# A change to a kernel

A Trainium2 kernel in Tile for eight cores. Each change is traced through the code before it is run; then its result is given, and at the end why.

## The inputs

The reference program's inputs, by name, type and shape, before any split over the cores:

~~~text
x: bfloat16 [2708, 512]
adj: bfloat16 [2708, 2708]
L0_gnn_W: bfloat16 [512, 512]
L0_gnn_b: bfloat16 [512]
L2_gnn_W_sa: bfloat16 [512, 512]
L2_gnn_a_sa: bfloat16 [1, 1024]
L2_gnn_W_gcnb: bfloat16 [512, 512]
L2_gnn_b_gcnb: bfloat16 [512]
L2_gnn_Wa: bfloat16 [1, 1024]
L2_gnn_ba: bfloat16 [1]
L2_gnn_Wb: bfloat16 [1, 1024]
L2_gnn_bb: bfloat16 [1]
L3_gnn_weight: bfloat16 [512, 512]
~~~

## The kernel

This version passes the check below.

~~~python
import math
from concourse import bass, mybir
from concourse.kernels.custom_comms.operand import DstId, remote_transfer
from concourse.libnrt import PhysicalAddress, get_dma_mask_from_physical, logical_to_physical_core_id
BF = mybir.dt.bfloat16
F16 = mybir.dt.float16
F32 = mybir.dt.float32
A = mybir.AluOpType
AF = mybir.ActivationFunctionType
N = 2708
D = 512
NT = 22
OWN = 339
ROWS = [(0, 128), (128, 128), (256, 83)]
PIECES = [(0, 8), (8, 16), (16, 22)]
E_SHIFT = 64.0
def kt(t):
    return 128 if t < 16 else 112 if t < NT - 1 else 100
def k0(t):
    return 128 * t if t < 16 else 2048 + 112 * (t - 16)
def input_shard_spec():
    return {}
def kernel(tc, ins, outs):
    nc = tc.nc
    x, adj, out = ins["x"], ins["adj"], outs[0]
    groups = [list(range(8))]
    from contextlib import ExitStack
    with ExitStack() as es:
        cpool = es.enter_context(tc.sbuf_pool(name="const", bufs=1))
        wk = es.enter_context(tc.sbuf_pool(name="work", bufs=2))
        pp = es.enter_context(tc.psum_pool(name="ps", bufs=8))
        def const(shape, dt, name):
            return cpool.tile(shape, dt, name=name)
        def bank(dt=F32):
            return pp.tile([128, 512 if dt == F32 else 1024], dt, name="bank", tag="bank")
        yg = cpool.tile([128, NT, D], F16, name="yg", tag="yg")
        x1g = cpool.tile([128, NT, D], F16, name="x1g", tag="x1g")
        x2g = const([128, NT, D], F16, "x2g")
        bag = const([128, NT, D], BF, "bag")
        srg = const([128, NT], F32, "srg")
        ces = ExitStack()
        cc = ces.enter_context(
            tc.collective(
                replica_groups=groups,
                shared_outs=[yg[:], x1g[:], x2g[:], bag[:], srg[:]],
                sems=15,
            )
        )
        sem_i = [0]
        E = mybir.EngineType
        es.enter_context(tc.manual_schedule(engines={E.PE, E.DVE, E.Activation, E.Pool, E.SP}))
        def gather(dst, src, p, width):
            nonlocal cc
            sem = cc.sems[sem_i[0]]
            sem_i[0] += 1
            t0, t1 = PIECES[p]
            q, m = (16, 128) if p < 2 else (14, 84)
            d = dst[: 8 * q, t0:t1, :] if width > 1 else dst[: 8 * q, t0:t1]
            pat = "R (c q) f -> S (q R) c f" if width > 1 else "R (c q) f -> S (q R) (c f)"
            inc = cc.remote_dma_broadcast_einops(d, src[:m], remote_sem=sem, repeat=pat, sizes={"q": q})
            cc.wait_inc(sem, inc, acquire=[d])
        warm = const([128, 1], F32, "warm")
        w0n = cpool.tile([128, 4, D], BF, name="w0n", tag="wn")
        nc.scalar.dma_start(out=w0n[:], in_=ins["L0_gnn_W"][:].rearrange("(t p) f -> p t f", p=128))
        pid = nc.sync.partition_id()
        pid = nc.s_assert_within(nc.sync.snap(pid), 0, 7)
        lrow = nc.s_assert_within(nc.sync.snap(pid - (pid // 4) * 4 + 2704), 2704, 2707)
        av = adj[0:2704, :].rearrange("(m r) f -> r m f", r=8)
        xv = x[0:2704, :].rearrange("(m r) f -> r m f", r=8)
        natall = cpool.tile([128, 3, N], BF, name="natall", tag="nat")
        nat = [natall[:, i, :] for i in range(3)]
        xo = [cpool.tile([128, D], BF, name=f"xo{i}", tag=f"xo{i}") for i in range(3)]
        for i, (o, n) in enumerate(ROWS):
            m = min(n, 338 - o)
            if i < 2:
                nc.sync.dma_start(out=xo[i][:m], in_=xv[bass.ds(pid, 1), o : o + m, :])
            if i == 1:
                nc.sync.dma_start(out=xo[2][:82], in_=xv[bass.ds(pid, 1), 256:338, :])
                nc.sync.dma_start(out=xo[2][82:83], in_=x[bass.ds(lrow, 1), :])
            nc.sync.dma_start(out=nat[i][:m], in_=av[bass.ds(pid, 1), o : o + m, :])
            if m < n:
                nc.sync.dma_start(out=nat[i][m:n], in_=adj[bass.ds(lrow, 1), :])
        nc.vector.memset(warm[:], 0.0)
        nc.scalar.activation(warm[:], warm[:], AF.Sqrt)
        identb = const([128, 128], BF, "identb")
        nc.gpsimd.memset(identb[:], 0.0)
        nc.gpsimd.affine_select(
            out=identb[:], in_=identb[:], pattern=[[-1, 128]], compare_op=A.not_equal, fill=1.0, base=0,
            channel_multiplier=1,
        )
        identh = const([128, 128], F16, "identh")
        nc.gpsimd.tensor_copy(identh[:], identb[:])
        onesh = const([128, 128], F16, "onesh")
        nc.vector.memset(onesh[:], 1.0)
        ones16 = const([128, 1], F16, "ones16")
        nc.vector.memset(ones16[:], 16.0)
        eps = const([128, 1], F32, "eps")
        nc.vector.memset(eps[:], 1e-5)
        nhalf = const([128, 1], F32, "nhalf")
        nc.gpsimd.memset(nhalf[:], -0.5)
        nc.vector.memset(srg[:], 0.0)
        adjT = const([128, NT, OWN], BF, "adjT")
        nc.gpsimd.memset(adjT[96:128, 16:22, :], 0.0)
        def last_rows(w, rhs, between):
            o, n = ROWS[2]
            sT = wk.tile([128, 4, 83], F16, name="sT", tag="sT", bufs=1)
            def turn(f):
                nc.tensor.transpose(tr[:n, f * 128 : f * 128 + 128], sT[:, f, :], identh[:])
            for f in range(4):
                av = bank()
                for t in range(NT):
                    k = kt(t)
                    nc.tensor.matmul(
                        av[:, :n], rhs[:k, t, f * 128 : f * 128 + 128], w[:k, t, o : o + n],
                        start=t == 0, stop=t == NT - 1,
                    )
                nc.scalar.copy(sT[:, f, :], av[:, :n])
            between()
            tr = bank(F16)
            for f in range(4):
                turn(f)
            return tr
        def zt():
            return wk.tile([128, D], F32, name="z", tag="z", bufs=4)
        def small(name, w=1):
            return wk.tile([128, w], F32, name=name, tag=name, bufs=4)
        def rpow(dst, src):
            nc.gpsimd.tensor_tensor(dst, src, nhalf[: src.shape[0]], A.pow)
        def w3_half(h):
            pb = bank(BF)
            for k in range(2):
                f = 2 * h + k
                for o in range(4):
                    c = k * 512 + o * 128
                    nc.tensor.transpose(pb[:, c : c + 128], w3n[:, o, f * 128 : f * 128 + 128], identb[:])
            return pb
        pbw = bank()
        for _ in range(7):
            nc.tensor.matmul(
                pbw[:], onesh[:], onesh[:].unsqueeze(1).broadcast_to([128, 4, 128]), start=True, stop=True
            )
        w0t = cpool.tile([128, 4, D], BF, name="w0t", tag="wt")
        incT = const([128, NT, OWN], F16, "incT")
        scr = incT[:, 0:8, :].rearrange("p a b -> p (a b)")[:, 0:N]
        rs3 = const([128, 3], F32, "rs3")
        d3 = const([128, 3], F32, "d3")
        c3 = const([128, 3], F32, "c3")
        nc.vector.memset(c3[:], 1.0)
        nc.vector.memset(rs3[:], 1.0)
        dd = [d3[:, i : i + 1] for i in range(3)]
        ys = [cpool.tile([128, D], F16, name=f"ys{i}", tag=f"ys{i}") for i in range(3)]
        nc.gpsimd.memset(ys[2][64:96], 0.0)
        xT = cpool.tile([128, 4, OWN], BF, name="xT", tag="xT")
        act_copy, dve_copy = nc.scalar.copy, nc.vector.tensor_copy
        def nat_transposes(i, a, b, eng):
            o, n = ROWS[i]
            pb = bank(BF)
            for t in range(a, b):
                k = kt(t)
                c = (t - a) * 128
                nc.tensor.transpose(pb[:k, c : c + n], nat[i][:n, k0(t) : k0(t) + k], identb[:n, :n])
            pv = pb[:].rearrange("p (a b) -> p a b", a=8)
            if b < NT:
                eng(adjT[:, a:b, o : o + n], pv[:, : b - a, :n])
            else:
                eng(adjT[:112, a : b - 1, o : o + n], pv[:112, : b - 1 - a, :n])
                eng(adjT[:100, b - 1, o : o + n], pv[:100, b - 1 - a, :n])
        def count(i):
            n = ROWS[i][1]
            nc.vector.tensor_scalar(scr[:n], nat[i][:n], 0.0, 0.0, A.is_gt, A.add, accum_out=c3[:n, i : i + 1])
        rsa = const([128, 1], F32, "rsa")
        def row_sum(i):
            n = ROWS[i][1]
            h = 1120 if i == 0 else 0
            if h:
                nc.scalar.activation(scr[:n, :h], nat[i][:n, :h], AF.Copy, accum_out=rsa[:n])
            nc.vector.tensor_scalar(
                scr[:n, h:], nat[i][:n, h:], 1.0, 1.0, A.mult, A.add, accum_out=rs3[:n, i : i + 1]
            )
            if h:
                nc.vector.tensor_tensor(rs3[:n, i : i + 1], rs3[:n, i : i + 1], rsa[:n], A.add)
            rpow(dd[i][:n], rs3[:n, i : i + 1])
        def x_transposes(i, eng):
            o, n = ROWS[i]
            pb = bank(BF)
            for f in range(4):
                nc.tensor.transpose(pb[:, f * 128 : f * 128 + n], xo[i][:n, f * 128 : f * 128 + 128], identb[:n, :n])
            eng(xT[:, :, o : o + n], pb[:, 0:512].rearrange("p (a b) -> p a b", a=4)[:, :, 0:n])
        yacc = [None] * 3
        def y_matmul(i):
            o, n = ROWS[i]
            yacc[i] = bank()
            for f in range(4):
                nc.tensor.matmul(yacc[i][:n], xT[:, f, o : o + n], w0t[:, f, :], start=f == 0, stop=f == 3)
        def y_out(i):
            n = ROWS[i][1]
            nc.scalar.activation(ys[i][:n], yacc[i][:n], AF.Identity, scale=dd[i][:n])
            gather(yg, ys[i], i, D)
        for h, eng in ((0, dve_copy), (1, dve_copy)):
            pb = bank(BF)
            for k in range(2):
                f = 2 * h + k
                for o in range(4):
                    c = k * 512 + o * 128
                    nc.tensor.transpose(pb[:, c : c + 128], w0n[:, o, f * 128 : f * 128 + 128], identb[:])
            eng(w0t[:, 2 * h : 2 * h + 2, :], pb[:].rearrange("p (a b) -> p a b", a=2))
        x_transposes(0, act_copy)
        y_matmul(0)
        row_sum(0)
        x_transposes(1, dve_copy)
        x_transposes(2, dve_copy)
        y_out(0)
        b0b = const([128, D], BF, "b0b")
        junk = const([1, 16], F16, "junk")
        nc.sync.dma_start(out=junk[:, 0:8], in_=ys[0][0:1, 0:8])
        nc.sync.dma_start(out=b0b[:], in_=ins["L0_gnn_b"][:].unsqueeze(0).broadcast_to([128, D]))
        nat_transposes(0, 0, 8, act_copy)
        row_sum(1)
        nat_transposes(0, 8, 16, dve_copy)
        y_matmul(1)
        nat_transposes(0, 16, 22, act_copy)
        y_out(1)
        nat_transposes(1, 0, 8, dve_copy)
        y_matmul(2)
        row_sum(2)
        nat_transposes(1, 8, 16, act_copy)
        nat_transposes(1, 16, 22, dve_copy)
        y_out(2)
        acc0 = [bank() for _ in range(2)] + [None]
        def rows_t(acc, w, rhs, i, ts):
            o, n = ROWS[i]
            for t in ts:
                k = kt(t)
                nc.tensor.matmul(acc[:n], w[:k, t, o : o + n], rhs[:k, t, :], start=t == 0, stop=t == NT - 1)
        def part_rows(acc, w, rhs, i, p):
            rows_t(acc, w, rhs, i, range(*PIECES[p]))
        part_rows(acc0[0], adjT, yg, 0, 0)
        nat_transposes(2, 0, 8, act_copy)
        count(0)
        count(1)
        nat_transposes(2, 8, 16, dve_copy)
        nat_transposes(2, 16, 22, act_copy)
        part_rows(acc0[1], adjT, yg, 1, 0)
        nc.sync.dma_start(out=junk[:, 8:16], in_=ys[2][0:1, 0:8])
        alb = const([128, 2, D], BF, "alb")
        nc.sync.dma_start(
            out=alb[:],
            in_=ins["L2_gnn_a_sa"][:].rearrange("a (k f) -> a k f", k=2).broadcast_to([128, 2, D]),
        )
        wsa = const([128, 4, D], BF, "wsa")
        nc.sync.dma_start(out=wsa[:], in_=ins["L2_gnn_W_sa"][:].rearrange("(t p) f -> p t f", p=128))
        wg = const([128, 4, D], BF, "wg")
        nc.sync.dma_start(out=wg[:], in_=ins["L2_gnn_W_gcnb"][:].rearrange("(t p) f -> p t f", p=128))
        w3n = cpool.tile([128, 4, D], BF, name="w3n", tag="wn")
        nc.sync.dma_start(out=w3n[:], in_=ins["L3_gnn_weight"][:].rearrange("(t p) f -> p t f", p=128))
        wab1 = const([128, 4, 2], BF, "wab1")
        wab2 = const([128, 2, D], BF, "wab2")
        bab = const([128, 2], BF, "bab")
        bgb = const([128, D], BF, "bgb")
        nc.sync.dma_start(out=bgb[:], in_=ins["L2_gnn_b_gcnb"][:].unsqueeze(0).broadcast_to([128, D]))
        for k, (w, b) in enumerate([("L2_gnn_Wa", "L2_gnn_ba"), ("L2_gnn_Wb", "L2_gnn_bb")]):
            with nc.allow_non_contiguous_dma(reason="small weight column"):
                nc.sync.dma_start(
                    out=wab1[:, :, k], in_=ins[w][0, 0:D].rearrange("(t p) -> p t", p=128)
                )
            nc.sync.dma_start(out=wab2[:, k, :], in_=ins[w][:, D : 2 * D].broadcast_to([128, D]))
            nc.sync.dma_start(out=bab[:, k : k + 1], in_=ins[b][:].unsqueeze(0).broadcast_to([128, 1]))
        def stats(z, n):
            st = small("st", 6)
            mv = small("mv", 2)
            nc.vector.bn_stats(st[:n], z[:n])
            nc.vector.bn_aggr(mv[:n], st[:n])
            return mv
        def std_of(mv, n):
            sd = small("sd")
            nc.scalar.activation(sd[:n], mv[:n, 1:2], AF.Sqrt, bias=eps[:n])
            return sd
        def rstd_of(mv, n):
            ve = small("ve")
            rs = small("rs")
            nc.vector.tensor_scalar(ve[:n], mv[:n, 1:2], 1e-5, None, A.add)
            rpow(rs[:n], ve[:n])
            return rs
        part_rows(acc0[0], adjT, yg, 0, 1)
        rows_t(acc0[0], adjT, yg, 0, range(16, 19))
        h3 = const([128, 3], F32, "h3")
        id3 = const([128, 3], F32, "id3")
        ideg = [id3[:, i : i + 1] for i in range(3)]
        hb = const([128, OWN], F16, "hb")
        pre = [cpool.tile([128, D], F32, name=f"pre{i}", tag=f"pre{i}") for i in range(3)]
        def pre_row(i):
            n = ROWS[i][1]
            nc.gpsimd.tensor_tensor(pre[i][:n], xo[i][:n], b0b[:n], A.add)
        def pre_row2(i):
            n = ROWS[i][1]
            dy = zt()
            nc.scalar.activation(dy[:n], ys[i][:n], AF.Identity, scale=dd[i][:n])
            nc.gpsimd.tensor_tensor(pre[i][:n], pre[i][:n], dy[:n], A.add)
        def inc_mask(a, b):
            s = (slice(None), slice(a, b), slice(None))
            nc.vector.tensor_scalar(incT[s], adjT[s], 0.0, None, A.is_gt)
        def inc_mul(a, b):
            s = (slice(None), slice(a, b), slice(None))
            nc.vector.tensor_tensor(
                incT[s], incT[s], hb[:].unsqueeze(1).broadcast_to([128, b - a, OWN]), A.mult
            )
        def inc_add(a, b, eng=nc.vector):
            s = (slice(None), slice(a, b), slice(None))
            eng.tensor_tensor(incT[s], incT[s], adjT[s], A.add)
        count(2)
        for i in range(3):
            pre_row(i)
        pre_row2(0)
        cm = const([128, 3], F32, "cm")
        nc.vector.tensor_scalar(cm[:], c3[:], 1e-24, None, A.max)
        nc.gpsimd.tensor_tensor(h3[:], cm[:], nhalf[:].broadcast_to([128, 3]), A.pow)
        pre_row2(1)
        pre_row2(2)
        inc_mask(0, 8)
        hc = const([128, 3], F32, "hc")
        nc.vector.tensor_scalar(hc[:], h3[:], 60000.0, None, A.min)
        pbh = bank()
        for i, (o, n) in enumerate(ROWS):
            dg = wk.tile([128, 128], F16, name="dgh", tag="dgh", bufs=8)
            nc.vector.tensor_scalar(dg[:n, :n], identb[:n, :n], hc[:n, i : i + 1], None, A.mult)
            nc.tensor.matmul(pbh[:, o : o + n], onesh[:n, :], dg[:n, :n], start=True, stop=True)
        rows_t(acc0[0], adjT, yg, 0, range(19, 22))
        nc.scalar.copy(hb[:], pbh[:, :OWN])
        inc_mask(8, 22)
        x1 = [cpool.tile([128, D], F16, name=f"x1_{i}", tag=f"x1_{i}") for i in range(3)]
        nc.gpsimd.memset(x1[2][64:96], 0.0)
        vcol = const([128, 4, 2], F32, "vcol")
        vb = const([128, 2, D], F16, "vb")
        def v_product(j):
            k, f = 1 - j // 4, j % 4
            pr = wk.tile([128, D], F32, name="vprod", tag="vprod", bufs=2)
            nc.gpsimd.tensor_tensor(pr[:], wsa[:, f, :], alb[:, k, :], A.mult)
            nc.scalar.activation(pr[:], pr[:], AF.Copy, accum_out=vcol[:, f, k : k + 1])
        def l0_end(i, fill, vs=()):
            n = ROWS[i][1]
            z = zt()
            nc.vector.scalar_tensor_tensor(z[:n], acc0[i][:n, :D], dd[i][:n], pre[i][:n], A.mult, A.add)
            mv = stats(z, n)
            sd = std_of(mv, n)
            for v in vs:
                v_product(v)
            fill()
            rs = small("rs")
            nc.vector.reciprocal(rs[:n], sd[:n])
            nc.vector.tensor_scalar(x1[i][:n], z[:n], mv[:n, 0:1], rs[:n], A.subtract, A.mult)
            gather(x1g, x1[i], i, D)
        inc_mul(0, 4)
        v_product(0)
        l0_end(0, lambda: inc_mul(4, 7), (1, 2))
        inc_mul(7, 8)
        inc_add(0, 4)
        part_rows(acc0[1], adjT, yg, 1, 1)
        part_rows(acc0[1], adjT, yg, 1, 2)
        v_product(3)
        l0_end(1, lambda: inc_add(4, 7), (4, 5))
        inc_add(7, 8)
        inc_mul(8, 16)
        for t in range(12, 16):
            inc_add(t, t + 1, nc.gpsimd)
        acc1 = [bank() for _ in range(2)] + [None]
        acc0[2] = last_rows(adjT, yg, lambda: rows_t(acc1[0], incT, x1g, 0, range(0, 4)))
        rows_t(acc1[0], incT, x1g, 0, range(4, 8))
        part_rows(acc1[1], incT, x1g, 1, 0)
        vdiag = {}
        def v_diag(k):
            for f in range(4):
                dg = wk.tile([128, 128], F16, name="dgh", tag="dgh", bufs=8)
                nc.gpsimd.tensor_tensor(dg[:], identb[:], vcol[:, f, k : k + 1].broadcast_to([128, 128]), A.mult)
                vdiag[k, f] = dg
        l0_end(2, lambda: inc_add(8, 12))
        part_rows(acc1[0], incT, x1g, 0, 1)
        rows_t(acc1[1], incT, x1g, 1, range(8, 12))
        v_product(6)
        v_product(7)
        inc_mul(16, 22)
        inc_add(16, 22)
        v_diag(1)
        v_diag(0)
        dg1 = const([128, 3], F32, "dg1")
        nc.vector.tensor_tensor(dg1[:], c3[:], h3[:], A.mult)
        nc.vector.scalar_tensor_tensor(dg1[:], rs3[:], -1.0, dg1[:], A.add, A.add)
        nc.vector.reciprocal(id3[:], dg1[:])
        scr2 = const([128, D], F16, "scr2")
        x2 = [const([128, D], F16, f"x2_{i}") for i in range(3)]
        sl = [const([128, 1], F32, f"sl{i}") for i in range(3)]
        sr = [const([128, 1], F32, f"sr{i}") for i in range(3)]
        nc.gpsimd.memset(x2[2][64:96], 0.0)
        nc.gpsimd.memset(sr[2][64:96], 0.0)
        slb = const([128, OWN], F16, "slb")
        cl = const([128, 3], F32, "cl")
        nc.gpsimd.memset(cl[:], 1.0)
        xd = [const([128, 2], F32, f"xd{i}") for i in range(3)]
        def dot(i, row, dst):
            n = ROWS[i][1]
            nc.vector.scalar_tensor_tensor(scr2[:n], x2[i][:n], 1.0, row[:n], A.mult, A.mult, accum_out=dst)
        diag = {}
        def sl_slow(i):
            n = ROWS[i][1]
            pr = wk.tile([128, D], F32, name="vprod", tag="vprod", bufs=2)
            nc.gpsimd.tensor_tensor(pr[:n], x2[i][:n], vb[:n, 0, :], A.mult)
            nc.scalar.activation(pr[:n], pr[:n], AF.Copy, accum_out=sl[i][:n])
        def sl_diag(i, eng):
            n = ROWS[i][1]
            dg = wk.tile([128, 128], F16, name="dgs", tag="dgs", bufs=3)
            eng.tensor_tensor(dg[:n, :n], identb[:n, :n], sl[i][:n].broadcast_to([n, n]), A.mult)
            diag[i] = dg
        def sr_dot(i):
            n = ROWS[i][1]
            dot(i, vb[:, 1, :], sr[i][:n])
        def l1_end(i, fill=None):
            n = ROWS[i][1]
            z = zt()
            nc.vector.scalar_tensor_tensor(z[:n], acc1[i][:n, :D], ideg[i][:n], x1[i][:n], A.mult, A.add)
            mv = stats(z, n)
            sd = std_of(mv, n)
            if fill:
                fill()
            rs = small("rs")
            nc.vector.reciprocal(rs[:n], sd[:n])
            nc.vector.tensor_scalar(x2[i][:n], z[:n], mv[:n, 0:1], rs[:n], A.subtract, A.mult)
            gather(x2g, x2[i], i, D)
        def l1_xd(i, k):
            n = ROWS[i][1]
            xdr = small("xdr")
            dot(i, wab2[:, k, :], xdr[:n])
            nc.vector.tensor_scalar(xd[i][:n, k : k + 1], xdr[:n], bab[:n, k : k + 1], 0.5, A.add, A.mult)
        mnz = cpool.tile([128, NT, OWN], F16, name="mnz", tag="nat")
        def mnz_part(a, b):
            nc.vector.tensor_scalar(mnz[:, a:b, :], adjT[:, a:b, :], 0.0, None, A.not_equal)
        mnz_part(0, 22)
        part_rows(acc1[0], incT, x1g, 0, 2)
        rows_t(acc1[1], incT, x1g, 1, range(12, 16))
        for k in (1, 0):
            pb = bank()
            for f in range(4):
                nc.tensor.matmul(pb[:, f * 128 : f * 128 + 128], onesh[:], vdiag[k, f][:], start=True, stop=True)
            nc.scalar.copy(vb[:, k, :], pb[:])
        l1_end(0)
        part_rows(acc1[1], incT, x1g, 1, 2)
        l1_end(1, lambda: sr_dot(0))
        gather(srg, sr[0], 0, 1)
        gacc = [bank() for _ in range(4)]
        GT = cpool.tile([128, 4, OWN], F16, name="GT", tag="GT")
        def g_part(f, p):
            g_t(f, range(*PIECES[p]))
        def g_t(f, ts):
            for t in ts:
                k = kt(t)
                nc.tensor.matmul(
                    gacc[f][:, :OWN], x2g[:k, t, f * 128 : f * 128 + 128], adjT[:k, t, :],
                    start=t == 0, stop=t == NT - 1,
                )
        acc1[2] = last_rows(incT, x1g, lambda: g_t(0, range(0, 3)))
        g_t(0, range(3, 8))
        for f in range(1, 3):
            g_part(f, 0)
        g_t(3, range(0, 4))
        sl_slow(0)
        def fill2():
            sl_slow(1)
            sr_dot(1)
        l1_end(2, fill2)
        dot(2, vb[:, 0, :], sl[2][:83])
        sl_diag(2, nc.vector)
        sl_diag(0, nc.gpsimd)
        sl_diag(1, nc.gpsimd)
        gather(srg, sr[1], 1, 1)
        sr_dot(2)
        gather(srg, sr[2], 2, 1)
        nc.scalar.activation(warm[:], warm[:], AF.Exp)
        pbs = bank()
        def sl_row(i):
            o, n = ROWS[i]
            nc.tensor.matmul(pbs[:, o : o + n], onesh[:n, :], diag[i][:n, :n], start=True, stop=True)
        for i in range(3):
            sl_row(i)
        nc.scalar.copy(slb[:], pbs[:, :OWN])
        g_t(3, range(4, 8))
        eT = incT
        srs = const([128, NT], F32, "srs")
        es2 = const([128, 2, OWN], F32, "es2")
        def e_shift(p):
            a, b = PIECES[p]
            nc.vector.tensor_scalar(srs[:, a:b], srg[:, a:b], -0.01, math.log(E_SHIFT), A.mult, A.add)
        def e_pair(t0):
            k = kt(t0)
            for t in (t0, t0 + 1):
                u = wk.tile([128, OWN], F16, name="u", tag="u", bufs=6)
                nc.vector.tensor_scalar(u[:k], slb[:k], srg[:k, t : t + 1], 0.0, A.add, A.max)
                nc.scalar.activation(eT[:k, t, :], u[:k], AF.Exp, bias=srs[:k, t : t + 1], scale=-0.99)
        def e_mask(t0):
            k = kt(t0)
            s = (slice(0, k), slice(t0, t0 + 2), slice(None))
            nc.vector.tensor_tensor(eT[s], eT[s], mnz[s], A.mult)
            if t0 == 0:
                nc.gpsimd.tensor_copy(es2[:], eT[s])
            else:
                nc.gpsimd.tensor_tensor(es2[:k], es2[:k], eT[s], A.add)
        def gt_out(f):
            nc.vector.tensor_copy(GT[:, f, :], gacc[f][:, :OWN])
        e_shift(0)
        e_pair(0)
        e_pair(2)
        e_mask(0)
        e_pair(4)
        e_mask(2)
        e_pair(6)
        e_mask(4)
        for f in range(4):
            g_part(f, 1)
        e_shift(1)
        e_pair(8)
        e_mask(6)
        e_pair(10)
        e_mask(8)
        e_pair(12)
        e_mask(10)
        e_pair(14)
        for f in range(4):
            g_part(f, 2)
        e_shift(2)
        gt_out(0)
        e_pair(16)
        gt_out(1)
        e_pair(18)
        e_mask(12)
        gt_out(2)
        gt_out(3)
        e_pair(20)
        e_mask(14)
        e_mask(16)
        e_mask(18)
        e_mask(20)
        bwt = cpool.tile([128, 4, D], BF, name="bwt", tag="wt")
        tb = [cpool.tile([128, D], F32, name=f"tb{i}", tag=f"pre{i}") for i in range(3)]
        aa = const([128, 2, 3], F32, "aa")
        ET = cpool.tile([128, 4, OWN], F16, name="ET", tag="xT")
        x3 = [cpool.tile([128, D], F16, name=f"x3_{i}", tag=f"ys{i}") for i in range(3)]
        bas = [cpool.tile([128, D], BF, name=f"bas{i}", tag=f"x1_{i}") for i in range(3)]
        nc.gpsimd.memset(bas[2][64:96], 0.0)
        xb = [None] * 3
        pbb = bank()
        def l2_b(i):
            o, n = ROWS[i]
            xb[i] = bank()
            for f in range(4):
                nc.tensor.matmul(xb[i][:n], GT[:, f, o : o + n], wg[:, f, :], start=f == 0, stop=f == 3)
            for f in range(4):
                nc.tensor.matmul(
                    pbb[:n, 2 * i : 2 * i + 2], GT[:, f, o : o + n], wab1[:, f, :], start=f == 0, stop=f == 3
                )
            nc.scalar.copy(tb[i][:n], xb[i][:n])
        def l2_gates():
            nc.vector.memset(aa[:], 0.0)
            for i in range(3):
                n = ROWS[i][1]
                for k in range(2):
                    nc.scalar.activation(
                        aa[:n, k, i : i + 1], pbb[:n, 2 * i + k : 2 * i + k + 1], AF.Tanh,
                        bias=xd[i][:n, k : k + 1], scale=0.5,
                    )
            nc.vector.tensor_scalar(aa[:], aa[:], 0.5, 0.5, A.mult, A.add)
        def l2_bias():
            for i in range(3):
                n = ROWS[i][1]
                bga = zt()
                nc.scalar.activation(bga[:n], bgb[:n], AF.Identity, scale=aa[:n, 1, i : i + 1])
                nc.vector.scalar_tensor_tensor(tb[i][:n], tb[i][:n], aa[:n, 1, i : i + 1], bga[:n], A.mult, A.add)
        for i in range(3):
            l2_b(i)
        eshb = wk.tile([128, 1024], F16, name="esh", tag="vprod", bufs=2)
        esh = eshb[:, 0 : 2 * OWN].rearrange("p (a b) -> p a b", a=2)
        s3 = const([128, 3], F32, "s3")
        nc.gpsimd.memset(s3[:], 1.0)
        def e_sums():
            esb = bank()
            for i, (o, n) in enumerate(ROWS):
                for h in range(2):
                    nc.tensor.matmul(
                        esb[:n, i : i + 1], esh[:, h, o : o + n], ones16[:], start=h == 0, stop=h == 1
                    )
            nc.vector.tensor_tensor(s3[:, 0:2], esb[:, 0:2], cl[:, 0:2], A.mult)
            nc.vector.tensor_tensor(s3[:83, 2:3], esb[:83, 2:3], cl[:83, 2:3], A.mult)
            nc.vector.tensor_scalar(s3[:], s3[:], 1e-5 * E_SHIFT, None, A.add)
            nc.vector.reciprocal(s3[:], s3[:])
            nc.vector.tensor_tensor(s3[:], s3[:], cl[:], A.mult)
            nc.vector.tensor_tensor(s3[:], s3[:], aa[:, 0, :], A.mult)
        def e_rows(i, hooks):
            o, n = ROWS[i]
            for f in range(4):
                acc = bank()
                for t in range(NT):
                    k = kt(t)
                    nc.tensor.matmul(
                        acc[:, :n], x2g[:k, t, f * 128 : f * 128 + 128], eT[:k, t, o : o + n],
                        start=t == 0, stop=t == NT - 1,
                    )
                nc.scalar.copy(ET[:, f, o : o + n], acc[:, :n])
                hook = hooks.get((i, f))
                if hook:
                    hook()
        vv = [None] * 3
        xa = [None] * 3
        zz = [None] * 3
        def l2_mm(i):
            o, n = ROWS[i]
            xa[i] = bank()
            for f in range(4):
                nc.tensor.matmul(xa[i][:n], ET[:, f, o : o + n], wsa[:, f, :], start=f == 0, stop=f == 3)
        def l2_v(i):
            n = ROWS[i][1]
            vv[i] = zt()
            nc.vector.scalar_tensor_tensor(vv[i][:n], xa[i][:n], s3[:n, i : i + 1], tb[i][:n], A.mult, A.add)
            nc.scalar.activation(vv[i][:n], vv[i][:n], AF.Tanh, scale=0.5)
        def l2_end(i):
            o, n = ROWS[i]
            z = vv[i]
            nc.vector.scalar_tensor_tensor(z[:n], z[:n], 0.5, x2[i][:n], A.mult, A.add)
            mv = stats(z, n)
            nc.vector.tensor_scalar(bas[i][:n], z[:n], mv[:n, 0:1], None, A.is_gt)
            gather(bag, bas[i], i, D)
            zz[i] = (z, mv)
        def l2_norm(i):
            n = ROWS[i][1]
            z, mv = zz[i]
            rs = rstd_of(mv, n)
            nc.vector.tensor_scalar(x3[i][:n], z[:n], mv[:n, 0:1], rs[:n], A.subtract, A.mult)
        def e_first():
            for i in range(3):
                for k in range(2):
                    l1_xd(i, k)
        def e_gates():
            for i in range(3):
                m = ROWS[i][1]
                nc.scalar.activation(cl[:m, i : i + 1], sl[i][:m], AF.Exp, scale=-0.01)
            l2_gates()
            nc.vector.tensor_scalar(esh, es2[:], 0.0625, None, A.mult)
        def e_out(i):
            l2_v(i)
            l2_end(i)
        hooks = {
            (0, 0): e_first, (0, 2): e_gates, (0, 3): l2_bias, (1, 0): e_sums, (1, 1): lambda: e_out(0),
            (2, 0): lambda: e_out(1),
        }
        e_rows(0, hooks)
        l2_mm(0)
        e_rows(1, hooks)
        wtr = [w3_half(0)]
        l2_mm(1)
        e_rows(2, hooks)
        wtr.append(w3_half(1))
        l2_mm(2)
        e_out(2)
        for h in range(2):
            nc.scalar.activation(bwt[:, 2 * h : 2 * h + 2, :], wtr[h][:].rearrange("p (a b) -> p a b", a=2), AF.Sign)
        for i in range(3):
            l2_norm(i)
        nc.scalar.activation(warm[:], warm[:], AF.Sqrt)
        ces.close()
        og = [yg[:, 0:8, :].bitcast(BF), yg[:, 8:16, :].bitcast(BF), x1g[:, 0:8, :].bitcast(BF)]
        cc = es.enter_context(
            tc.collective(replica_groups=groups, shared_outs=[yg[:], x1g[:]], sems=3, stream="out")
        )
        def send_rows(i, src):
            n = ROWS[i][1]
            for arm in tc.SwitchCoreId([E.Pool], n=256):
                rank = arm.logical % 8
                base = arm.logical - rank
                phys = [logical_to_physical_core_id(base + r, arm.node_id_4, trn_type="TRN2") for r in range(8)]
                assert phys[rank] == arm.pa.phys
                masks = [get_dma_mask_from_physical(p, phys[0]) for p in phys]
                pa = PhysicalAddress.from_phys(phys[0])
                cc.remote_dma_fused(
                    [
                        remote_transfer(
                            dst_ids=[DstId(rid=pa.rid, pnc=pa.pnc)],
                            dma_engine_mask=masks[rank],
                            remote_sem=cc.sems[i].sem,
                            src=src[:n],
                            dst=og[i][:n, rank, :],
                        )
                    ]
                )
                if rank == 0:
                    cc.wait_inc(cc.sems[i], sum(bin(m).count("1") for m in masks), acquire=[og[i][:n]])
        BT = cpool.tile([128, 4, OWN], F16, name="BT", tag="GT")
        accs = {}
        def l3_part(i, pieces):
            for f in range(4):
                l3_f(i, f, pieces)
        def l3_f(i, f, pieces):
                o, n = ROWS[i]
                if (i, f) not in accs:
                    accs[i, f] = bank()
                acc = accs[i, f]
                for p in pieces:
                    for t in range(*PIECES[p]):
                        k = kt(t)
                        nc.tensor.matmul(
                            acc[:, :n], bag[:k, t, f * 128 : f * 128 + 128], adjT[:k, t, o : o + n],
                            start=t == 0, stop=t == NT - 1,
                        )
                if 2 in pieces:
                    nc.scalar.copy(BT[:, f, o : o + n], acc[:, :n])
        def l3_end(i):
            o, n = ROWS[i]
            z = zt()
            cuts = [0, 128, 320, 512] if i == 2 else [0, 512]
            nh = len(cuts) - 1
            st = wk.tile([128, 3, 6], F32, name="st2", tag="st2", bufs=2)
            mv = small("mv", 2)
            for h in range(nh):
                ps = bank()
                c = slice(cuts[h], cuts[h + 1])
                w = cuts[h + 1] - cuts[h]
                for f in range(4):
                    nc.tensor.matmul(ps[:n, :w], BT[:, f, o : o + n], bwt[:, f, c], start=f == 0, stop=f == 3)
                nc.vector.scalar_tensor_tensor(z[:n, c], ps[:n, :w], 0.0, x3[i][:n, c], A.max, A.add)
                nc.vector.bn_stats(st[:n, h, :], z[:n, c])
            nc.vector.bn_aggr(mv[:n], st[:n, :nh, :])
            sd = std_of(mv, n)
            rs = small("rs")
            nc.vector.reciprocal(rs[:n], sd[:n])
            zo = cpool.tile([128, D], BF, name=f"zo{i}", tag=f"xo{i}")
            nc.vector.tensor_scalar(zo[:n], z[:n], mv[:n, 0:1], rs[:n], A.subtract, A.mult)
            send_rows(i, zo)
            m = min(n, 338 - o)
            nc.sync.dma_start(
                out=out[8 * o : 8 * (o + m), :].rearrange("(p r) f -> p r f", r=8), in_=og[i][:m]
            )
            if m < n:
                nc.scalar.dma_start(out=out[8 * (o + m) : N, :].unsqueeze(0), in_=og[i][m:n, 0:4, :])
        l3_part(0, [0])
        l3_part(0, [1])
        l3_part(1, [0])
        l3_part(0, [2])
        l3_f(1, 0, [1, 2])
        l3_end(0)
        for f in range(1, 4):
            l3_f(1, f, [1, 2])
        l3_f(2, 0, [0, 1])
        l3_end(1)
        l3_f(2, 0, [2])
        for f in range(1, 4):
            l3_f(2, f, [0, 1, 2])
        l3_end(2)
~~~

## The check

Each version is built for the chip and then run in the instruction-level simulator with its race detector on. The run must end, and the outputs must be finite and agree with the reference within bounds. A version can fail by a data race, a semaphore race, a deadlock, NaN or inf, wrong values, a read of memory that it has not written, or a refusal by the build. The simulator fills memory that was never written with NaN and refuses most reads of bytes that still belong to an earlier tile. Tile gives a tile its slot at its first write; tiles of one tag take their slots in the order in which the code first writes them, while other ready work may be reordered; a deadlock over slots is found when the kernel is built. The race detector takes semaphore waits and drains, with what follows from them, as order. Queue order serves between TensorE's matmuls and transposes, except in the row-tile case below; on another engine it does not order a compute instruction's write after an earlier compute instruction's read, whatever the distance. It also counts as data races, when nothing orders them, two engines on one PSUM bank and 32-partition quadrant, reads included; two matmuls from different row tiles of one tiling mode into one bank and quadrant; and two Pool instructions in which different Q7 cores both read or both write the same 16 partitions, the cores being counted from each operand's start partition. A wait on an engine's compute instruction covers its earlier compute instructions. Most reads of SBUF or PSUM bytes last written under another tensor's name are refused, padding included.

## Change 1, to the kernel above

~~~diff
--- before.py
+++ after.py
@@ -211,7 +211,7 @@
         x_transposes(2, dve_copy)
         y_out(0)
         b0b = const([128, D], BF, "b0b")
-        junk = const([1, 16], F16, "junk")
+        junk = const([1, 32], F16, "junk")
         nc.sync.dma_start(out=junk[:, 0:8], in_=ys[0][0:1, 0:8])
         nc.sync.dma_start(out=b0b[:], in_=ins["L0_gnn_b"][:].unsqueeze(0).broadcast_to([128, D]))
         nat_transposes(0, 0, 8, act_copy)
@@ -349,10 +349,8 @@
             nc.vector.reciprocal(rs[:n], sd[:n])
             nc.vector.tensor_scalar(x1[i][:n], z[:n], mv[:n, 0:1], rs[:n], A.subtract, A.mult)
             gather(x1g, x1[i], i, D)
-        inc_mul(0, 4)
-        v_product(0)
-        l0_end(0, lambda: inc_mul(4, 7), (1, 2))
-        inc_mul(7, 8)
+        l0_end(0, lambda: inc_mul(0, 4), (0, 1, 2))
+        inc_mul(4, 8)
         inc_add(0, 4)
         part_rows(acc0[1], adjT, yg, 1, 1)
         part_rows(acc0[1], adjT, yg, 1, 2)
@@ -435,12 +433,12 @@
         mnz_part(0, 22)
         part_rows(acc1[0], incT, x1g, 0, 2)
         rows_t(acc1[1], incT, x1g, 1, range(12, 16))
+        l1_end(0)
         for k in (1, 0):
             pb = bank()
             for f in range(4):
                 nc.tensor.matmul(pb[:, f * 128 : f * 128 + 128], onesh[:], vdiag[k, f][:], start=True, stop=True)
             nc.scalar.copy(vb[:, k, :], pb[:])
-        l1_end(0)
         part_rows(acc1[1], incT, x1g, 1, 2)
         l1_end(1, lambda: sr_dot(0))
         gather(srg, sr[0], 0, 1)
@@ -645,13 +643,13 @@
             l2_end(i)
         hooks = {
             (0, 0): e_first, (0, 2): e_gates, (0, 3): l2_bias, (1, 0): e_sums, (1, 1): lambda: e_out(0),
-            (2, 0): lambda: e_out(1),
         }
         e_rows(0, hooks)
         l2_mm(0)
         e_rows(1, hooks)
         wtr = [w3_half(0)]
         l2_mm(1)
+        e_out(1)
         e_rows(2, hooks)
         wtr.append(w3_half(1))
         l2_mm(2)
@@ -707,34 +705,63 @@
                         )
                 if 2 in pieces:
                     nc.scalar.copy(BT[:, f, o : o + n], acc[:, :n])
-        def l3_end(i):
-            o, n = ROWS[i]
-            z = zt()
-            cuts = [0, 128, 320, 512] if i == 2 else [0, 512]
-            nh = len(cuts) - 1
-            st = wk.tile([128, 3, 6], F32, name="st2", tag="st2", bufs=2)
-            mv = small("mv", 2)
-            for h in range(nh):
-                ps = bank()
-                c = slice(cuts[h], cuts[h + 1])
-                w = cuts[h + 1] - cuts[h]
-                for f in range(4):
-                    nc.tensor.matmul(ps[:n, :w], BT[:, f, o : o + n], bwt[:, f, c], start=f == 0, stop=f == 3)
-                nc.vector.scalar_tensor_tensor(z[:n, c], ps[:n, :w], 0.0, x3[i][:n, c], A.max, A.add)
-                nc.vector.bn_stats(st[:n, h, :], z[:n, c])
-            nc.vector.bn_aggr(mv[:n], st[:n, :nh, :])
-            sd = std_of(mv, n)
-            rs = small("rs")
-            nc.vector.reciprocal(rs[:n], sd[:n])
-            zo = cpool.tile([128, D], BF, name=f"zo{i}", tag=f"xo{i}")
-            nc.vector.tensor_scalar(zo[:n], z[:n], mv[:n, 0:1], rs[:n], A.subtract, A.mult)
-            send_rows(i, zo)
+        def store(i):
+            o, n = ROWS[i]
             m = min(n, 338 - o)
             nc.sync.dma_start(
                 out=out[8 * o : 8 * (o + m), :].rearrange("(p r) f -> p r f", r=8), in_=og[i][:m]
             )
             if m < n:
                 nc.scalar.dma_start(out=out[8 * (o + m) : N, :].unsqueeze(0), in_=og[i][m:n, 0:4, :])
+        def l3_end(i):
+            o, n = ROWS[i]
+            z = zt()
+            cuts = [0, 128, 320, 512] if i == 2 else [0, 512]
+            nh = len(cuts) - 1
+            st = wk.tile([128, 3, 6], F32, name="st2", tag="st2", bufs=2)
+            mv = small("mv", 2)
+            pss = [bank() for _ in range(nh)]
+            def mm(h, fs):
+                for f in fs:
+                    nc.tensor.matmul(
+                        pss[h][:n, : cuts[h + 1] - cuts[h]], BT[:, f, o : o + n], bwt[:, f, cuts[h] : cuts[h + 1]],
+                        start=f == 0, stop=f == 3,
+                    )
+            def zst(h):
+                c = slice(cuts[h], cuts[h + 1])
+                nc.vector.scalar_tensor_tensor(
+                    z[:n, c], pss[h][:n, : cuts[h + 1] - cuts[h]], 0.0, x3[i][:n, c], A.max, A.add
+                )
+            def bst(h):
+                nc.vector.bn_stats(st[:n, h, :], z[:n, cuts[h] : cuts[h + 1]])
+            if nh == 1:
+                mm(0, range(4))
+                zst(0)
+                bst(0)
+            else:
+                mm(0, range(3))
+                mm(1, range(3))
+                mm(0, [3])
+                mm(1, [3])
+                mm(2, range(4))
+                zst(0)
+                zst(1)
+                bst(0)
+                zst(2)
+                bst(1)
+                bst(2)
+            nc.vector.bn_aggr(mv[:n], st[:n, :nh, :])
+            sd = std_of(mv, n)
+            if i:
+                nc.sync.dma_start(out=junk[0:1, 8 * i : 8 * i + 2], in_=sd[0:1, 0:1].bitcast(F16))
+                store(i - 1)
+            rs = small("rs")
+            nc.vector.reciprocal(rs[:n], sd[:n])
+            zo = cpool.tile([128, D], BF, name=f"zo{i}", tag=f"xo{i}")
+            nc.vector.tensor_scalar(zo[:n], z[:n], mv[:n, 0:1], rs[:n], A.subtract, A.mult)
+            send_rows(i, zo)
+            if i == 2:
+                store(2)
         l3_part(0, [0])
         l3_part(0, [1])
         l3_part(1, [0])
~~~

### Trace

1. The hunks in order.
- `junk` grows from [1, 16] to [1, 32] F16.
- L0 end: `inc_mul(0, 4)` and `v_product(0)` move into `l0_end(0, ...)`; `inc_mul(4, 7)` and `inc_mul(7, 8)` become `inc_mul(4, 8)`. Buffers: `incT`, `vcol`, tag `vprod`.
- `l1_end(0)` moves ahead of the two `vb` banks.
- `e_out(1)` leaves hook (2, 0) and follows `l2_mm(1)`.
- `store(i)` is split out of `l3_end`. `l3_end` gets reordered matmuls and DVE work for i = 2, a DMA from `sd` into `junk`, and `store(i - 1)` before `send_rows(i)`.

2. Does the larger `junk` fit? With per-partition bytes rounded up to 32:
- `yg`, `x1g`, `x2g`, `bag`: 4 × 22528 = 90112. `srg` 96. `adjT` and `incT`: 2 × 14944 = 29888.
- Tags `wn`, `wt` with `wsa`, `wg`: 16384. Tag `nat`: 16256. `xo`, `ys`, `x1`, `x2`: 12288. `pre`: 6144. Running total 171168.
- `warm`, the identities, `onesh`, the small constants, `rs3`, `d3`, `c3`, `rsa`: 1024. `xT` and `GT`: 5440. `b0b`, `alb`, `wab1`, `wab2`, `bab`, `bgb`: 6208. Running total 183840.
- `h3` through `s3`, with `hb`, `vb`, `scr2`, `slb`, `es2`: 7872. Running total 191712.
- Work pool: `sT` 672, `z` 8192, `vprod` 4096, `dgh` 2048, `dgs` 768, `u` 4224, six small tags 768, `st2` 192, in all 20960. Running total 212672.
- `junk` is 32 bytes before and 64 after, giving 212704 and 212736. The Trainium skill's SBUF page puts usable space at about 208 KiB, which is 212992. The sum stays just below that, so it fits by this count.

3. Does `incT` still get mask, multiply, add in that order? `inc_mask(0, 8)` and `inc_mask(8, 22)` come before. The fill now multiplies slots 0 to 3, then `inc_mul(4, 8)` does 4 to 7, then `inc_add(0, 4)`. Slots 4 to 6 are added in the fill of `l0_end(1, ...)` and slot 7 by `inc_add(7, 8)`. Each slot is multiplied once, before its add. `hb` is written by `nc.scalar.copy(hb[:], pbh[:, :OWN])` ahead of all of it.

4. Can `v_product` block? The calls run 0, 1, 2 in `l0_end(0)`, 3, then 4 and 5, then 6 and 7, so every `vcol` column is written once. Tag `vprod` has two slots. Pool's product 2 waits for Activation to finish product 0, which stands behind `std_of`. That waits for DVE's statistics, which wait for `acc0[0]` and `pre[0]`. `pre[0]` is Pool work queued earlier, and the closing matmuls `range(19, 22)` are queued earlier on TensorE. No edge returns to product 2.

5. Does the earlier `l1_end(0)` read anything unwritten? It reads `acc1[0]`, closed by `part_rows(acc1[0], incT, x1g, 0, 2)` just above, `ideg[0]` from `nc.vector.reciprocal(id3[:], dg1[:])`, and `x1[0]`. It has no fill and does not touch `vb`. The first reader of `vb` is `sr_dot(0)` in `l1_end(1, ...)`, still after both copies. On Activation, `std_of` now precedes the `vb` copies and depends only on DVE. The gather order stays x2g 0, x2g 1, srg 0, so the semaphore indices agree on all cores.

6. Is `e_out(1)` ready after `l2_mm(1)`? It reads `xa[1]`, `s3` from hook (1, 0), and `tb[1]` from hook (0, 3), all earlier. `hooks.get((2, 0))` returns None and `if hook:` skips it. Activation now runs the Tanh ahead of the row-2 `ET` copies. The Tanh waits on DVE, which waits on `l2_mm(1)`, and that needs only row-1 `ET`. TensorE may fill free banks during row 2 and then stall on copies, but nothing the Tanh needs lies behind that stall. The `z` tag order remains three `bga`, then `vv[0]`, `vv[1]`, `vv[2]`. Bag gathers stay 0, 1, 2, for 15 gathers against `sems=15`.

7. Do the banks of `l3_end` run out? Before `l3_part(0, [2])`, eight accumulators are live. That call copies four out. `l3_f(1, 0, [1, 2])` frees a fifth, leaving three; `l3_end(0)` takes one. `l3_end(1)` takes one beside `accs[2, 0]`. Before `l3_end(2)` every accumulator has been copied to `BT`, so three banks fit in eight. First writes follow the order 0, 1, 2.

8. Does interleaving groups 0 and 1 destroy a partial sum? The PSUM page says a first matmul clears bits over its own 2 KiB bank on the written quadrants, so two open groups that both start in one bank on the same quadrants would break. Here `pss[0]` and `pss[1]` are separate tiles, each [128, 512] F32 = 2048 bytes, a full bank. Group 0 sees f = 0, 1, 2, then 3; group 1 likewise; group 2 runs 0 to 3. Widths 128, 192, 192 match the slices of `bwt` and of `x3`. Each group has `start` at 0 and `stop` at 3.

9. DVE for i = 2 runs zst 0, zst 1, bst 0, zst 2, bst 1, bst 2, then `bn_aggr` over `st[:n, :3, :]`. Each bst follows its zst, and all three `st` columns are filled. The Vector page warns that a same-engine read after write needs a semaphore; the reads name the same tiles, so Tile supplies the waits. Each bank is read by DVE only after its closing matmul.

10. Is the new DMA legal? `sd[0:1, 0:1].bitcast(F16)` turns one F32 value into two F16, matching `junk[0:1, 8 * i : 8 * i + 2]`: columns 8 to 9 for i = 1, 16 to 17 for i = 2, within 32. No cast occurs, so the SP queue is allowed. Both offsets are even bytes. Columns 8 to 9 were written by the `ys[2]` DMA; that write after write is on one tile and tracked. The size-changing bitcast on a one-element view has no printed definition; two elements is the natural result. `sd` partition 0 is written by `std_of`. `junk` is never read.

11. Does delaying the stores race or hang? `store(0)` reads `og[0]`, acquired by `cc.wait_inc(cc.sems[i], ..., acquire=[og[i][:n]])` in `send_rows(0, ...)`, earlier in the program. The sequence is send 0, store 0, send 1, store 1, send 2, store 2, as before the change. SP waits for `sd`, which needs Activation and DVE but no store. Pool's sends need `zo`, not SP. `og[0]` and `og[1]` are disjoint slots of `yg`, and `og[2]` lies in `x1g`, so a late `store(0)` is not overwritten by send 1. The last row's Activation DMA occurs only in `store(2)`, after everything else.

12. Weighing: every moved read has its writer earlier, and the queue waits form no cycle. The riskiest new access is the `sd` DMA into `junk`, closed by `sd = std_of(mv, n)` just above it and the width of 32. The small remaining doubts are the bitcast view and the narrow space margin. The forecast is a pass.

Verdict before the run: it passes the check (chance of passing: 88 in 100).

### Result

The version produced NaN or inf.

~~~text
concourse.bass_interp.WorkerFailure: Worker process crashed during simulation: 4 (exit code 1)
Worker 4 raised bass_rust.NonfiniteError: sd_2503 has 1 nan elements, 50%
~~~

## Trying a fix

The message names an `sd` tile on core 3: 1 element NaN, 50%, so the view has two elements. Only `in_=sd[0:1, 0:1].bitcast(F16)`, which the change added, reads `sd` that way. `std_of` writes one F32 square root; the DMA presents its halves as two F16 numbers. The low half holds mantissa bits, and five ones at its top with a nonzero rest spell an F16 NaN, though the F32 value is finite. That is likely here: values differ by core, and only core 3 is named. A repair can move the word as F32 into F32 and keep the wait on `sd`. An F32 tile needs no bitcast and takes over `junk`'s added 32 bytes. The `junk` DMAs from `ys` are F16 throughout.

~~~diff
--- before.py
+++ after.py
@@ -212,5 +212,6 @@
         y_out(0)
         b0b = const([128, D], BF, "b0b")
-        junk = const([1, 32], F16, "junk")
+        junk = const([1, 16], F16, "junk")
+        sdj = const([1, 2], F32, "sdj")
         nc.sync.dma_start(out=junk[:, 0:8], in_=ys[0][0:1, 0:8])
         nc.sync.dma_start(out=b0b[:], in_=ins["L0_gnn_b"][:].unsqueeze(0).broadcast_to([128, D]))
@@ -754,5 +755,5 @@
             sd = std_of(mv, n)
             if i:
-                nc.sync.dma_start(out=junk[0:1, 8 * i : 8 * i + 2], in_=sd[0:1, 0:1].bitcast(F16))
+                nc.sync.dma_start(out=sdj[0:1, i - 1 : i], in_=sd[0:1, 0:1])
                 store(i - 1)
             rs = small("rs")
~~~

The DMA now reads one finite F32 square root and writes column 0 or 1 of `sdj`, so no half word is judged as a number. It still waits for `sd` ahead of `store(i - 1)`. Space is unchanged: 32 bytes each for `junk` and `sdj` against 64 before. The copy is F32 to F32, legal on SP. The remaining risk is a fault in the delayed stores or the last row's reordered work that this stop hid; the trace's count finds none. Chance of passing: 90 in 100.

The patched version passed the check.

The pass confirms that `sd` was finite: a true NaN would have failed as F32 too. It was not run on a chip. The patch only quiets the check: it moves the same four bytes under their own type, gives up nothing and adds no order. One correction to the cause: the "five ones at its top" are the five bits below the half's top bit, which is the F16 sign.

## Why change 1 failed

The rule, from the message and the stated check, is that a non-finite element in the source of a DMA such as this one fails the run, judged in the dtype of the access. Before the change no DMA read `sd`, and `junk` took only F16 values from F16 tiles. The upper half could be at fault only for a float32 exponent field of at least 248, which the square root of a finite float32 never reaches, so the NaN was in the low half. On a chip this is a plain copy of four bytes into a buffer that nothing reads, so only the checker objects (not run).

The trace in hindsight. Step 10 went wrong. It closed the bitcast on shape, dtype and alignment, and assumed that finite float32 data stays finite under the view. It never wrote out the bits of each half, although the check lists NaN or inf among the ways a version fails. The F32 in `small`, `wk.tile([128, w], F32, name=name, tag=name, bufs=4)`, beside the F16 view settles it.

Step 12 kept the bitcast as a doubt, but as one of definition rather than of values. It also wrongly called the `sd` DMA closed by its writer and the width of 32, neither of which says what the two halves hold.

Step 11 holds on the order of sends and stores, and it counts SP's wait for `sd`, behind which `store(0)` and `store(1)` now stand.

Step 2's total serves the patched version too, since 32 bytes for `junk` and 32 for `sdj` equal the 64 it counted.

To carry over. When an added read views a tile through a bitcast to another float type, write out which bits each element of the view holds, since bits that are finite under the tile's own type can form NaN or inf under the view's, and the simulator judges the view. Matching byte counts and element counts do not settle it.
